# A change to a kernel

A Trainium2 kernel in Tile for eight cores. Each change is traced through the code before it is run; then its result is given, and at the end why.

## The inputs

From the reference program:

~~~python
kernel_name = 'mk_adaln_d1_jaxref_r8_25ebad'
~~~

The reference program's inputs, by name, type and shape, before any split over the cores:

~~~text
L0_attn_hidden_states: bfloat16 [8, 256, 256]
L0_attn_Wq: bfloat16 [256, 256]
L0_attn_Wk: bfloat16 [64, 256]
L0_attn_Wv: bfloat16 [64, 256]
L0_attn_Wo: bfloat16 [256, 256]
L0_ffn_gate_w: bfloat16 [16, 256]
L0_ffn_expert_bias: bfloat16 [16]
L0_ffn_w1: bfloat16 [16, 256, 176]
L0_ffn_w2: bfloat16 [16, 176, 256]
L0_ffn_w3: bfloat16 [16, 256, 176]
L0_ffn_sw1: bfloat16 [256, 352]
L0_ffn_sw2: bfloat16 [352, 256]
L0_ffn_sw3: bfloat16 [256, 352]
L0_c: bfloat16 [8, 256]
L0_wmod: bfloat16 [256, 1536]
~~~

## The kernel

This version passes the check below.

~~~python
import numpy as np
import ml_dtypes
import concourse.bass as bass
from concourse import mybir
from concourse.libnrt import PhysicalAddress, get_dma_mask_from_physical, logical_to_physical_core_id
BF = mybir.dt.bfloat16
F32 = mybir.dt.float32
AF = mybir.ActivationFunctionType
OP = mybir.AluOpType
AX = mybir.AxisListType
EIGHT = ("core_a", "core_b", "hbm")
def input_shard_spec():
    return {
        "L0_attn_hidden_states": (EIGHT, None, None),
        "L0_c": (EIGHT, None),
    }
def _rope_tables():
    inv = (1.0 / np.float32(1000000.0) ** (np.arange(0, 32, 2, dtype=np.float32) / np.float32(32))).astype(np.float32)
    fr = np.arange(256, dtype=np.float32)[:, None] * inv[None, :]
    cos = np.concatenate([np.cos(fr), np.cos(fr)], 1)
    sin = np.concatenate([-np.sin(fr), np.sin(fr)], 1)
    t = np.stack([cos, sin], 1).astype(np.float32)
    return np.ascontiguousarray(t.reshape(2, 128, 2, 32).transpose(1, 0, 2, 3).reshape(128, 128))
NEG = -30000.0
C_ID, C_MA, C_MB, C_B20, C_B21, C_L, C_F = range(7)
def _consts():
    c = np.zeros((128, 8, 128), np.float32)
    c[:, C_ID] = np.eye(128)
    r = np.arange(128) % 64
    w = np.arange(128)
    c[:, C_MA] = np.where(w[None] <= r[:, None], 0.0, NEG)
    c[:, C_MB] = np.where((w[None] >= r[:, None] + 1) & (w[None] <= r[:, None] + 64), 0.0, NEG)
    t = np.arange(128)
    b20 = np.zeros((128, 128))
    b20[t[64:], t[64:] - 64] = 1
    b20[:64, 0] = 1
    b21 = np.zeros((128, 128))
    b21[t[:64], t[:64] + 64] = 1
    b21[64:, 0] = 1
    c[:, C_B20] = b20
    c[:, C_B21] = b21
    c[:, C_L, 127] = 1
    c[:, C_F, 0] = 1
    c[:64, 7, :64] = np.eye(64)
    c[64:, 7, 64:] = np.eye(64) - np.kron(np.eye(2), np.full((32, 32), 1.0 / 32))
    return c.reshape(128, 8 * 128).astype(ml_dtypes.bfloat16)
def kernel(tc, ins, outs):
    nc = tc.nc
    out = outs[0]
    x_d = ins["L0_attn_hidden_states"]
    c_d = ins["L0_c"]
    V, S, G, T, SP = nc.vector, nc.scalar, nc.gpsimd, nc.tensor, nc.sync
    const_d = nc.inline_tensor(_consts(), name="k_consts")
    rope_d = nc.inline_tensor(_rope_tables(), name="k_rope")
    with tc.sbuf_pool(name="sb", bufs=1) as sb, tc.psum_pool(name="ps", bufs=1) as pp:
        def bank(n, shape, dt=F32, name="bank"):
            return pp.tile(shape, dt, tag=f"b{n}", name=name)
        def t(shape, dt, name):
            return sb.tile(shape, dt, name=name, tag=name)
        with tc.manual_schedule(engines={ET.PE, ET.Activation, ET.DVE, ET.Pool, ET.SP}):
            _body(tc, nc, ins, out, t, bank, sb, const_d, rope_d)
ET = mybir.EngineType
def _body(tc, nc, ins, out, t, bank, sb, const_d, rope_d):
    x_d = ins["L0_attn_hidden_states"]
    c_d = ins["L0_c"]
    V, S, G, T, SP = nc.vector, nc.scalar, nc.gpsimd, nc.tensor, nc.sync
    S.preload_act_table_set("exp_and_others")
    x = t([128, 2, 256], BF, "x")
    SP.dma_start(out=x[:], in_=x_d[0].rearrange("(t p) f -> p t f", p=128))
    wmod = t([128, 2, 1536], BF, "wmod")
    wmod_v = ins["L0_wmod"][:, :].rearrange("(p j) f -> p j f", p=128)
    SP.dma_start(out=wmod[:, :, 0:512], in_=wmod_v[:, :, 0:512])
    con = t([128, 7, 128], BF, "con")
    conv = const_d[:, :].rearrange("p (a b) -> p a b", a=8)
    idt = t([128, 128], BF, "idt")
    S.dma_start(out=idt[:], in_=conv[:, 0])
    idn = idt[:]
    cT = t([128, 2], BF, "cT")
    G.dma_start(out=cT[:], in_=c_d[0].rearrange("(p j) -> p j", p=128))
    wq = t([128, 2, 256], BF, "wq")
    SP.dma_start(out=wq[:], in_=ins["L0_attn_Wq"][:, :].rearrange("(t p) f -> p t f", p=128))
    wkv = t([128, 256], BF, "wkv")
    S.dma_start(out=wkv[0:64, :], in_=ins["L0_attn_Wk"][:, :])
    S.dma_start(out=wkv[64:128, :], in_=ins["L0_attn_Wv"][:, :])
    cen = t([128, 128], BF, "cen")
    SP.dma_start(out=cen[:], in_=conv[:, 7])
    rope = t([128, 2, 2, 32], F32, "rope")
    SP.dma_start(out=rope[:], in_=rope_d[:, :].rearrange("p (a b c) -> p a b c", a=2, b=2))
    SP.dma_start(out=con[:], in_=conv[:, 0:7])
    SP.dma_start(out=wmod[:, :, 512:1536], in_=wmod_v[:, :, 512:1536])
    wo = t([128, 2, 256], BF, "wo")
    SP.dma_start(out=wo[:], in_=ins["L0_attn_Wo"][:, :].rearrange("(t p) f -> p t f", p=128))
    gw = t([16, 256], BF, "gw")
    SP.dma_start(out=gw[:], in_=ins["L0_ffn_gate_w"][:, :])
    eb = t([128, 16], BF, "eb")
    SP.dma_start(out=eb[:], in_=ins["L0_ffn_expert_bias"][:].unsqueeze(0).to_broadcast([128, 16]))
    sw13 = t([128, 2, 2, 352], BF, "sw13")
    SP.dma_start(out=sw13[:, 0], in_=ins["L0_ffn_sw1"][:, :].rearrange("(j p) f -> p j f", p=128))
    SP.dma_start(out=sw13[:, 1], in_=ins["L0_ffn_sw3"][:, :].rearrange("(j p) f -> p j f", p=128))
    w13 = t([128, 2, 2, 16, 176], BF, "w13")
    for m, nm_ in ((0, "L0_ffn_w1"), (1, "L0_ffn_w3")):
        v = ins[nm_][:, :, :].rearrange("e (j p) i -> j p e i", p=128)
        for j in range(2):
            SP.dma_start(out=w13[:, m, j], in_=v[j])
    sw2 = t([128, 3, 256], BF, "sw2")
    SP.dma_start(out=sw2[:, 0:2], in_=ins["L0_ffn_sw2"][0:256, :].rearrange("(t p) d -> p t d", p=128))
    SP.dma_start(out=sw2[0:96, 2], in_=ins["L0_ffn_sw2"][256:352, :])
    w2 = t([128, 22, 256], BF, "w2")
    w2v = ins["L0_ffn_w2"][:, :, :].rearrange("e i d -> (e i) d").rearrange("(p t) d -> p t d", p=128)
    SP.dma_start(out=w2[:], in_=w2v)
    vn = t([128, 2, 2, 33], BF, "vn")
    G.memset(vn[:, :, :, 32:33], 1.0)
    g3 = t([128, 25, 256], BF, "g3")
    G.memset(g3[96:128, 24], 0.0)
    cmp = t([128, 2, 4, 4], F32, "cmp")
    G.memset(cmp[:], 0.0)
    mhalf = t([128, 1], F32, "mhalf")
    G.memset(mhalf[:], -0.5)
    def rsqrt(dst, v):
        G.tensor_scalar(dst, v, 1e-5, None, OP.add)
        G.tensor_tensor(dst, dst, mhalf[:, 0:1], OP.pow)
    st = t([128, 2, 6], F32, "st")
    mv = t([128, 2, 2], F32, "mv")
    rs = t([128, 2], F32, "rs")
    xh = t([128, 2, 256], BF, "xh")
    th = t([128, 2], F32, "th")
    S.activation(th[:], cT[:], AF.Tanh, scale=0.5)
    ch = t([128, 2], F32, "ch")
    scf = t([128, 2], F32, "scf")
    sc = t([128, 3, 2], BF, "sc")
    res = t([128, 2, 2], F32, "res")
    for tt in range(2):
        V.bn_stats(st[:, tt], x[:, tt])
    for tt in range(2):
        V.bn_aggr(mv[:, tt], st[:, tt])
        rsqrt(rs[:, tt:tt + 1], mv[:, tt, 1:2])
    V.tensor_scalar(ch[:], cT[:], 0.5, None, OP.mult)
    V.scalar_tensor_tensor(scf[:], th[:], 1.0, ch[:], OP.add, OP.mult)
    V.tensor_copy(sc[:, 0], scf[:])
    for tt in range(2):
        V.tensor_scalar(xh[:, tt], x[:, tt], mv[:, tt, 0:1], rs[:, tt:tt + 1], OP.subtract, OP.mult)
    G.tensor_tensor(res[:, 0], scf[:], sc[:, 0], OP.subtract)
    G.tensor_copy(sc[:, 1], res[:, 0])
    G.tensor_tensor(res[:, 1], res[:, 0], sc[:, 1], OP.subtract)
    G.tensor_copy(sc[:, 2], res[:, 1])
    scb = t([128, 3, 2, 128], BF, "scb")
    G.tensor_copy(scb[:], sc[:].unsqueeze(3).to_broadcast([128, 3, 2, 128]))
    wqkvT = t([128, 2, 384], BF, "wqkvT")
    wps = bank(1, [128, 2, 256], BF, name="wT_ps")
    wps2 = bank(6, [128, 2, 128], name="wT2_ps")
    for j in range(2):
        for ot in range(2):
            T.transpose(wps[:, j, ot * 128:(ot + 1) * 128], wq[:, ot, j * 128:(j + 1) * 128], idn)
    S.copy(wqkvT[:, :, 0:256], wps[:])
    mps = bank(0, [128, 4], name="mod_ps")
    for n in range(4):
        for k in range(2):
            T.matmul(mps[:, n:n + 1], wmod[:, k, n * 128:(n + 1) * 128], sc[:, 0, k:k + 1], start=(k == 0), stop=(k == 1))
    hps = []
    for tt in range(2):
        ps = [bank(n, [128, 128], BF, name="hT_ps") for n in ((2, 7), (3, 1))[tt]]
        hps.append(ps)
        for j in range(2):
            T.transpose(ps[j][:], xh[:, tt, j * 128:(j + 1) * 128], idn)
    for j in range(2):
        T.matmul(wps2[:, j], wkv[:, j * 128:(j + 1) * 128], cen[:], start=True, stop=True)
    S.copy(wqkvT[:, :, 256:384], wps2[:])
    sa = t([128, 2], F32, "sa")
    ca1 = t([128, 2], F32, "ca1")
    V.tensor_copy(sa[:], mps[:, 0:2])
    V.tensor_scalar(ca1[:], mps[:, 2:4], 1.0, None, OP.add)
    hT = t([128, 2, 256], BF, "hT")
    for tt in range(2):
        S.activation(hT[:, 1, tt * 128:(tt + 1) * 128], hps[tt][1][:], AF.Identity, bias=sa[:, 1:2], scale=ca1[:, 1:2])
        V.tensor_scalar(hT[:, 0, tt * 128:(tt + 1) * 128], hps[tt][0][:], ca1[:, 0:1], sa[:, 0:1], OP.mult, OP.add)
    qps = []
    for tt in range(2):
        qp = bank(4 + tt, [128, 384], name="qkv_ps")
        qps.append(qp)
        for j in range(2):
            T.matmul(qp[:], hT[:, j, tt * 128:(tt + 1) * 128], wqkvT[:, j], start=(j == 0), stop=(j == 1))
    m2 = bank(6, [128, 2, 3], name="ga_ps")
    for j in range(2):
        for k in range(2):
            T.matmul(m2[:, j], wmod[:, k, 512 + j * 128: 512 + (j + 1) * 128], sc[:, :, k], start=(k == 0), stop=(k == 1))
    gas = t([128, 2], F32, "gas")
    gaf = t([128, 2], F32, "gaf")
    gb = t([128, 256], F32, "gb")
    def floor_mag(eng, dst, g, shape, name):
        ab = t(shape, F32, name + "_ab")
        eng.tensor_scalar(ab[:], g[:], 0.25, -0.25, OP.max, OP.add)
        sn = t(shape, F32, name + "_sn")
        eng.tensor_scalar(sn[:], g[:], -0.25, None, OP.min)
        eng.tensor_tensor(ab[:], ab[:], sn[:], OP.add)
        eng.tensor_scalar(sn[:], g[:], 0.0, 0.5, OP.is_ge, OP.mult)
        eng.tensor_tensor(dst[:], ab[:], sn[:], OP.add)
    sps = []
    for i in range(4):
        sp = bank(i, [128, 4, 128], name="s_ps")
        sps.append(sp)
        T.matmul(sp[:, 1:4], idn, con[:, C_MB].unsqueeze(1).to_broadcast([128, 3, 128]), start=True, stop=False, skip_group_check=True)
        T.matmul(sp[:, 0], idn, con[:, C_MA], start=False, stop=False, skip_group_check=True)
    gb_ps = bank(7, [128, 256], name="gb_ps")
    for n in range(6):
        T.matmul(gb_ps[:], scb[:, n // 2, n % 2], wmod[:, n % 2, 1280:1536], start=(n == 0), stop=(n == 5))
    m3 = bank(6, [128, 4], name="mod2_ps")
    for n in range(4):
        for k in range(2):
            base = 768 + n * 128
            T.matmul(m3[:, n:n + 1], wmod[:, k, base: base + 128], sc[:, 0, k:k + 1], start=(k == 0), stop=(k == 1))
    qf = t([128, 2, 12, 32], F32, "qf")
    sq = t([128, 2, 12, 32], F32, "sq")
    for tt in range(2):
        S.copy(qf[:, tt].rearrange("p h d -> p (h d)"), qps[tt][:])
    for tt in range(2):
        S.activation(sq[:, tt], qf[:, tt], AF.Square)
    gb0 = t([128, 256], F32, "gb0")
    S.preload_act_table_set("sqrt_and_others")
    S.copy(gb0[:], gb_ps[:])
    ra = t([128, 2, 10, 32], F32, "ra")
    rb = t([128, 2, 10, 32], F32, "rb")
    rr = t([128, 2, 10, 32], F32, "rr")
    s1 = t([128, 2, 10], F32, "s1")
    s2 = t([128, 2, 12], F32, "s2")
    mq = t([128, 2, 12], F32, "mq")
    G.memset(mq[:], 0.0)
    eps6 = t([128, 1], F32, "eps6")
    G.memset(eps6[:], 1e-6)
    sdq = t([128, 2, 12], F32, "sdq")
    var = t([128, 2, 12], F32, "var")
    rq = t([128, 2, 12], F32, "rq")
    nb = t([128, 2, 2], F32, "nb")
    qs = t([128, 2, 4, 128], BF, "qs")
    qkT = t([128, 4, 256], BF, "qkT")
    dga = t([128, 2, 128], BF, "dga")
    def rope_mul(eng, tt, a, e):
        n = e - a
        eng.tensor_tensor(ra[:, tt, a:e], qf[:, tt, a:e], rope[:, tt, 0].unsqueeze(1).to_broadcast([128, n, 32]), OP.mult)
        for z in range(2):
            eng.tensor_tensor(rb[:, tt, a:e, z * 16:(z + 1) * 16], qf[:, tt, a:e, (1 - z) * 16:(2 - z) * 16],
                              rope[:, tt, 1, z * 16:(z + 1) * 16].unsqueeze(1).to_broadcast([128, n, 16]), OP.mult)
    def rope_add(eng, tt, a, e):
        eng.tensor_tensor(rr[:, tt, a:e], ra[:, tt, a:e], rb[:, tt, a:e], OP.add)
    def stats(tt):
        V.tensor_reduce(s2[:, tt], sq[:, tt], AX.X, OP.add)
        V.tensor_reduce(s1[:, tt], rr[:, tt], AX.X, OP.add)
    def stats2(tt):
        V.scalar_tensor_tensor(mq[:, tt, 0:10], s1[:, tt], 1.0 / 1024, s1[:, tt], OP.mult, OP.mult)
    def stats3(tt):
        V.scalar_tensor_tensor(var[:, tt], s2[:, tt], 1.0 / 32, mq[:, tt], OP.mult, OP.subtract)
        S.activation(sdq[:, tt], var[:, tt], AF.Sqrt, bias=eps6[:])
    def stats4(tt):
        V.reciprocal(rq[:, tt], sdq[:, tt])
        G.tensor_tensor(nb[:, tt], s1[:, tt, 8:10], rq[:, tt, 8:10], OP.mult)
        G.tensor_scalar(nb[:, tt], nb[:, tt], -1.0 / 32, None, OP.mult)
        G.tensor_tensor(vn[:, tt, :, 0:32], qf[:, tt, 10:12], rq[:, tt, 10:12].unsqueeze(2).to_broadcast([128, 2, 32]), OP.mult)
    def qnorm(tt):
        V.tensor_tensor(qs[:, tt, 0:2].rearrange("p a (h d) -> p (a h) d", d=32), rr[:, tt, 0:8],
                        rq[:, tt, 0:8].unsqueeze(2).to_broadcast([128, 8, 32]), OP.mult)
    def knorm(tt):
        for a in range(2):
            S.activation(qs[:, tt, 2 + a].rearrange("p (r d) -> p r d", d=32), rr[:, tt, 8 + a].unsqueeze(1).to_broadcast([128, 4, 32]),
                         AF.Identity, bias=nb[:, tt, a:a + 1], scale=rq[:, tt, 8 + a:9 + a])
    def knorm1():
        for a in range(2):
            V.tensor_scalar(qs[:, 1, 2 + a].rearrange("p (r d) -> p r d", d=32), rr[:, 1, 8 + a].unsqueeze(1).to_broadcast([128, 4, 32]),
                            rq[:, 1, 8 + a:9 + a], nb[:, 1, a:a + 1], OP.mult, OP.add)
    def qktrans(tt):
        pt = bank(4 + tt, [128, 4, 128], BF, name="qkT_ps")
        for a in range(4):
            T.transpose(pt[:, a], qs[:, tt, a], idn)
        V.tensor_copy(qkT[:, :, tt * 128:(tt + 1) * 128], pt[:])
    woT = t([128, 2, 256], BF, "woT")
    gT = t([128, 2, 16], BF, "gT")
    vw_ps = bank(7, [128, 4, 66], name="vw_ps")
    B = {(0, 0): C_ID, (0, 1): C_L, (1, 0): C_ID, (1, 1): C_F, (2, 0): C_B20, (2, 1): C_B21, (3, 0): C_F, (3, 1): C_ID}
    vw = t([128, 4, 66], BF, "vw")
    def emit_vw():
        for b in range(4):
            for tt in range(2):
                T.matmul(vw_ps[:, b], con[:, B[b, tt]], vn[:, tt].rearrange("p h d -> p (h d)"), start=(tt == 0), stop=(tt == 1))
        S.copy(vw[:], vw_ps[:])
    scl = 256.0 / (np.sqrt(32.0) * 30.0)
    x2 = t([128, 2, 256], F32, "x2")
    st2 = t([128, 2, 6], F32, "st2")
    mv2 = t([128, 2, 2], F32, "mv2")
    rs2 = t([128, 2], F32, "rs2")
    sd2 = t([128, 2], F32, "sd2")
    eps5 = t([128, 1], F32, "eps5")
    G.memset(eps5[:], 1e-5)
    xh2 = t([128, 2, 2, 128], BF, "xh2")
    h2T = t([128, 2, 256], BF, "h2T")
    attT = t([128, 2, 256], BF, "attT")
    on = t([128, 4, 4, 32], BF, "on")
    ths, mxs, tms, prs, pTps, pTs, ops = ({} for _ in range(7))
    def scores(u):
        hf, i = divmod(u, 4)
        for b in (2 * hf, 2 * hf + 1):
            k0 = (0, 0, 64, 128)[b]
            for hh in range(2):
                T.matmul(sps[i][hh * 64:(hh + 1) * 64, b], qkT[32 * i:32 * i + 32, hh, 64 * b:64 * b + 64],
                         qkT[32 * i:32 * i + 32, 2 + hh, k0:k0 + 128], start=False, stop=True, skip_group_check=True,
                         tile_position=(32 * i, 64 * hh))
    def tanh(u):
        hf, i = divmod(u, 4)
        ths[u] = t([128, 2, 128], F32, f"th{u}")
        S.activation(ths[u][:], sps[i][:, 2 * hf:2 * hf + 2], AF.Tanh, scale=float(scl))
    def vmax(u):
        mxs[u] = t([128, 2], F32, f"mx{u}")
        V.tensor_reduce(mxs[u][:], ths[u][:], AX.X, OP.max)
    def vsub(u):
        tms[u] = t([128, 2, 128], F32, f"tm{u}")
        V.tensor_tensor(tms[u][:], ths[u][:], mxs[u][:].unsqueeze(2).to_broadcast([128, 2, 128]), OP.subtract)
    def exp(u):
        prs[u] = t([128, 2, 128], BF, f"pr{u}")
        S.activation(prs[u][:], tms[u][:], AF.Exp, scale=30.0)
    def ptrans(u):
        pTps[u] = bank(4 + u % 2, [128, 2, 128], BF, name="pT_ps")
        for b in range(2):
            T.transpose(pTps[u][:, b], prs[u][:, b], idn)
    def pcopy(u):
        pTs[u] = t([128, 2, 128], BF, f"pT{u}")
        S.copy(pTs[u][:], pTps[u][:])
    def pv(u):
        hf, i = divmod(u, 4)
        ops[u] = bank(6 + u % 2, [128, 2, 33], name="o_ps")
        for b in range(2):
            for hh in range(2):
                T.matmul(ops[u][hh * 64:(hh + 1) * 64, b], pTs[u][:, b, hh * 64:(hh + 1) * 64], vw[:, 2 * hf + b, 33 * hh:33 * hh + 33],
                         start=True, stop=True, tile_position=(0, 64 * hh))
    rcs = {}
    def orecip(u):
        rcs[u] = t([128, 2], F32, f"rc{u}")
        V.reciprocal(rcs[u][:], ops[u][:, :, 32])
    def omul(u):
        hf, i = divmod(u, 4)
        V.tensor_tensor(on[:, 2 * hf:2 * hf + 2, i], ops[u][:, :, 0:32], rcs[u][:].unsqueeze(2).to_broadcast([128, 2, 32]), OP.mult)
    def post1(tt):
        otp = bank(tt, [128, 2, 128], BF, name="oT_ps")
        for b in range(2):
            T.transpose(otp[:, b], on[:, 2 * tt + b].rearrange("p i d -> p (i d)"), idn)
        V.tensor_copy(attT[:, :, tt * 128:(tt + 1) * 128].rearrange("p h (b r) -> p b h r", b=2), otp[:].rearrange("p b (h r) -> p b h r", h=2))
    xps = []
    for tt in range(2):
        xps.append(None)
    def post2a(tt):
        xps[tt] = bank(2 + tt, [128, 256], name="wo_ps")
        T.matmul(xps[tt][:], idn, x[:, tt], start=True, stop=False)
    def post2(tt):
        for j in range(2):
            T.matmul(xps[tt][:], attT[:, j, tt * 128:(tt + 1) * 128], woT[:, j], start=False, stop=(j == 1))
        V.bn_stats(st2[:, tt], xps[tt][:])
        V.bn_aggr(mv2[:, tt], st2[:, tt])
    def post2b(tt):
        S.activation(sd2[:, tt:tt + 1], mv2[:, tt, 1:2], AF.Sqrt, bias=eps5[:])
        V.reciprocal(rs2[:, tt:tt + 1], sd2[:, tt:tt + 1])
    def post3a(tt):
        V.tensor_scalar(xh2[:, tt].rearrange("p j q -> p (j q)"), xps[tt][:], mv2[:, tt, 0:1], rs2[:, tt:tt + 1], OP.subtract, OP.mult)
    def post3b(tt):
        ps = [bank(((0, 1), (4, 5))[tt][j], [128, 128], BF, name="h2T_ps") for j in range(2)]
        for j in range(2):
            T.transpose(ps[j][:], xh2[:, tt, j], idn)
        V.tensor_scalar(h2T[:, 0, tt * 128:(tt + 1) * 128], ps[0][:], cb1[:, 0:1], sb_[:, 0:1], OP.mult, OP.add)
        S.activation(h2T[:, 1, tt * 128:(tt + 1) * 128], ps[1][:], AF.Identity, bias=sb_[:, 1:2], scale=cb1[:, 1:2])
    wz = t([128, 512], BF, "wz")
    G.memset(wz[:], 0.0)
    def warm(n):
        ps = bank(7, [128, 512], name="warm_ps")
        for _ in range(n):
            T.matmul(ps[:], wz[:, 0:128], wz[:], start=True, stop=True)
    rope_mul(V, 0, 0, 8)
    rope_mul(G, 0, 8, 10)
    rope_add(V, 0, 0, 8)
    rope_add(G, 0, 8, 10)
    V.tensor_reduce(gas[:], m2[:], AX.X, OP.add)
    stats(0)
    rope_mul(G, 1, 8, 10)
    rope_add(G, 1, 8, 10)
    G.tensor_tensor(ra[:, 1, 0:8], qf[:, 1, 0:8], rope[:, 1, 0].unsqueeze(1).to_broadcast([128, 8, 32]), OP.mult)
    stats2(0)
    V.tensor_tensor(rb[:, 1, 0:8, 0:16], qf[:, 1, 0:8, 16:32], rope[:, 1, 1, 0:16].unsqueeze(1).to_broadcast([128, 8, 16]), OP.mult)
    stats3(0)
    V.tensor_tensor(rb[:, 1, 0:8, 16:32], qf[:, 1, 0:8, 0:16], rope[:, 1, 1, 16:32].unsqueeze(1).to_broadcast([128, 8, 16]), OP.mult)
    V.tensor_reduce(s2[:, 1], sq[:, 1], AX.X, OP.add)
    rope_add(V, 1, 0, 8)
    stats4(0)
    V.tensor_reduce(s1[:, 1], rr[:, 1], AX.X, OP.add)
    stats2(1)
    qnorm(0)
    knorm(0)
    stats3(1)
    S.preload_act_table_set("exp_and_others")
    qktrans(0)
    for u in range(4):
        scores(u)
    stats4(1)
    qnorm(1)
    knorm1()
    qktrans(1)
    sb_ = t([128, 2], F32, "sb_")
    cb1 = t([128, 2], F32, "cb1")
    V.tensor_copy(sb_[:], m3[:, 0:2])
    V.tensor_scalar(cb1[:], m3[:, 2:4], 1.0, None, OP.add)
    floor_mag(G, gaf, gas, [128, 2], "ga")
    for hb in range(2):
        G.tensor_scalar(dga[:, hb], idn, gaf[:, hb:hb + 1], None, OP.mult)
    floor_mag(G, gb, gb0, [128, 256], "gb")
    tanh(0)
    tanh(1)
    vmax(0)
    vmax(1)
    vsub(0)
    emit_vw()
    wops = bank(6, [128, 2, 256], name="woT_ps")
    for j in range(2):
        for hb in range(2):
            T.matmul(wops[:, j, hb * 128:(hb + 1) * 128], wo[:, hb, j * 128:(j + 1) * 128], dga[:, hb], start=True, stop=True)
    gps = bank(4, [128, 2, 16], BF, name="gT_ps")
    for j in range(2):
        T.transpose(gps[:, j], gw[:, j * 128:(j + 1) * 128], idn[0:16, 0:16])
    V.tensor_copy(gT[:], gps[:])
    exp(0)
    vsub(1)
    for k in range(2, 11):
        if k < 8:
            tanh(k)
        if k - 1 < 8:
            exp(k - 1)
        if k - 2 < 8:
            ptrans(k - 2)
            pcopy(k - 2)
        if k == 2:
            S.copy(woT[:], wops[:])
        if k < 8:
            vmax(k)
        if 0 <= k - 3 < 8:
            pv(k - 3)
            orecip(k - 3)
        if k < 8:
            vsub(k)
        if 0 <= k - 3 < 8:
            omul(k - 3)
        if 4 <= k + 2 < 8:
            scores(k + 2)
        if k == 7:
            post1(0)
        if k == 8:
            post2a(0)
            post2(0)
    S.preload_act_table_set("sqrt_and_others")
    post2a(1)
    post1(1)
    post2b(0)
    post3a(0)
    post2(1)
    post3b(0)
    post2b(1)
    S.preload_act_table_set("silu_and_others")
    post3a(1)
    warm(4)
    post3b(1)
    warm(1)
    order = [22, 23, 24] + list(range(22))
    pairs = [order[i:i + 2] for i in range(0, 25, 2)]
    NP = len(pairs)
    def lhs(m, j, ft):
        if ft < 22:
            return w13[:, m, j].rearrange("p e (q t) -> p (e q) t", t=22)[:, :, ft]
        lo = (ft - 22) * 128
        return sw13[:, m, j, lo:min(lo + 128, 352)]
    cwB = t([128, 256], BF, "cwB")
    ph = {}
    def gemm1(p):
        a, b = bank(2 * (p % 3), [128, 2, 256], name="h1_ps"), bank(2 * (p % 3) + 1, [128, 2, 256], name="h3_ps")
        ph[p] = (a, b)
        for m in range(2):
            for q, ft in enumerate(pairs[p]):
                M = 96 if ft == 24 else 128
                for j in range(2):
                    T.matmul(ph[p][m][0:M, q], lhs(m, j, ft), h2T[:, j], start=(j == 0), stop=(j == 1))
    sls, h3s = {}, {}
    def act1(p):
        n = len(pairs[p])
        sls[p] = sb.tile([128, 2, 256], BF, name="sl", tag="sl", bufs=6)
        h3s[p] = sb.tile([128, 2, 256], BF, name="h3s", tag="h3s", bufs=6)
        a, b = ph[p]
        for (M, q0, q1) in segs(p):
            S.activation(sls[p][0:M, q0:q1], a[0:M, q0:q1], AF.Silu)
        for (M, q0, q1) in segs(p):
            S.copy(h3s[p][0:M, q0:q1], b[0:M, q0:q1])
    def segs(p):
        if 24 in pairs[p]:
            return [(96 if ft == 24 else 128, q, q + 1) for q, ft in enumerate(pairs[p])]
        return [(128, 0, len(pairs[p]))]
    def prod(p):
        for (M, q0, q1) in segs(p):
            f0 = pairs[p][q0]
            V.tensor_tensor(g3[0:M, f0:f0 + q1 - q0], sls[p][0:M, q0:q1], h3s[p][0:M, q0:q1], OP.mult)
    def cwmul(p):
        for q, ft in enumerate(pairs[p]):
            if ft < 22:
                V.tensor_tensor(g3[:, ft], g3[:, ft], cwB[:], OP.mult)
    yps = [None, None]
    cnt = [0, 0]
    def gemm2(p, tt):
        if yps[tt] is None:
            yps[tt] = bank(6 + tt, [128, 256], name="y_ps")
        for ft in pairs[p]:
            M = 96 if ft == 24 else 128
            rhs = w2[:, ft] if ft < 22 else sw2[0:M, ft - 22]
            T.matmul(yps[tt][:], g3[0:M, ft, tt * 128:(tt + 1) * 128], rhs, start=(cnt[tt] == 0), stop=(cnt[tt] == 24))
            cnt[tt] += 1
    every = []
    for tt in range(2):
        every.append(t([128, 8, 256], BF, f"every{tt}"))
        G.memset(every[tt][:], 0.0)
    lg = bank(6, [128, 2, 16], name="lg_ps")
    for tt in range(2):
        for j in range(2):
            T.matmul(lg[:, tt], h2T[:, j, tt * 128:(tt + 1) * 128], gT[:, j], start=(j == 0), stop=(j == 1))
    tg = t([128, 2, 16], F32, "tg")
    S.activation(tg[:], lg[:], AF.Tanh, scale=0.5)
    for tt in range(2):
        S.copy(x2[:, tt], xps[tt][:])
    for p in range(4):
        gemm1(p)
        act1(p)
    sg = t([128, 2, 16], F32, "sg")
    V.tensor_scalar(sg[:], tg[:], 0.5, 0.5, OP.mult, OP.add)
    sbi = t([128, 2, 16], F32, "sbi")
    V.tensor_tensor(sbi[:], sg[:], eb[:].unsqueeze(1).to_broadcast([128, 2, 16]), OP.add)
    gs = t([128, 2, 4], F32, "gs")
    V.tensor_reduce(gs[:], sbi[:].rearrange("p t (g e) -> p t g e", g=4), AX.X, OP.max)
    for g in range(4):
        if g > 0:
            V.tensor_tensor(cmp[:, :, g, 0:g], gs[:, :, 0:g], gs[:, :, g:g + 1].to_broadcast([128, 2, g]), OP.is_ge)
        if g < 3:
            V.tensor_tensor(cmp[:, :, g, g + 1:4], gs[:, :, g + 1:4], gs[:, :, g:g + 1].to_broadcast([128, 2, 3 - g]), OP.is_gt)
    rk = t([128, 2, 4], F32, "rk")
    V.tensor_reduce(rk[:], cmp[:], AX.X, OP.add)
    ng = t([128, 2, 4], F32, "ng")
    V.tensor_scalar(ng[:], rk[:], 1.5, -1e30, OP.is_ge, OP.mult)
    ms = t([128, 2, 16], F32, "ms")
    V.tensor_tensor(ms[:].rearrange("p t (g e) -> p t g e", g=4), sbi[:].rearrange("p t (g e) -> p t g e", g=4),
                    ng[:].unsqueeze(3).to_broadcast([128, 2, 4, 4]), OP.add)
    m8 = t([128, 2, 8], F32, "m8")
    sel = t([128, 2, 16], F32, "sel")
    for tt in range(2):
        V.max(m8[:, tt], ms[:, tt])
        V.tensor_scalar(sel[:, tt], ms[:, tt], m8[:, tt, 3:4], None, OP.is_ge)
    wu = t([128, 2, 16], F32, "wu")
    V.tensor_tensor(wu[:], sel[:], sg[:], OP.mult)
    ws = t([128, 2], F32, "ws")
    V.tensor_reduce(ws[:], wu[:], AX.X, OP.add)
    wr = t([128, 2], F32, "wr")
    V.reciprocal(wr[:], ws[:])
    cwx = t([128, 2, 16, 8], BF, "cwx")
    for tt in range(2):
        V.tensor_scalar(cwx[:, tt], wu[:, tt].unsqueeze(2).to_broadcast([128, 16, 8]), wr[:, tt:tt + 1], None, OP.mult)
    cw_ps = bank(7, [128, 256], name="cw_ps")
    for tt in range(2):
        T.matmul(cw_ps[:, tt * 128:(tt + 1) * 128], cwx[:, tt].rearrange("p e r -> p (e r)"), idn, start=True, stop=True)
    prod(0)
    V.tensor_copy(cwB[:], cw_ps[:])
    for p in range(4, NP):
        gemm1(p)
        act1(p)
        if p >= 5:
            gemm2(p - 5, 0)
        prod(p - 3)
        cwmul(p - 3)
    for p in range(NP - 3, NP):
        prod(p)
        cwmul(p)
    for p in range(NP - 5, NP):
        gemm2(p, 0)
    with tc.collective(replica_groups=[list(range(8))], shared_outs=[e[:] for e in every], sems=2) as cc:
        for tt in range(2):
            if tt == 1:
                for p in range(NP):
                    gemm2(p, 1)
            yg = t([128, 256], F32, f"yg{tt}")
            V.tensor_tensor(yg[:], yps[tt][:], gb[:], OP.mult)
            mine = t([128, 256], BF, f"mine{tt}")
            V.tensor_tensor(mine[:], yg[:], x2[:, tt], OP.add)
            for arm in tc.SwitchCoreId([ET.Pool]):
                rank = arm.logical % 8
                base = arm.logical - rank
                phys = [logical_to_physical_core_id(base + r, arm.node_id_4) for r in range(8)]
                masks = [get_dma_mask_from_physical(p, phys[0]) for p in phys]
                to = PhysicalAddress.from_phys(phys[0])
                cc.remote_dma(every[tt][:, rank], mine[:], remote_sem=cc.sems[tt], pid=to.pnc, routing_id=to.rid,
                              dma_engine_mask=masks[rank])
                if rank == 0:
                    cc.wait_inc(cc.sems[tt], sum(bin(m).count("1") for m in masks), acquire=[every[tt][:]])
            SP.dma_start(out=out[:, tt * 128:(tt + 1) * 128, :].rearrange("r p f -> p r f"), in_=every[tt][:])
~~~

## The check

Each version is built for the chip and then run in the instruction-level simulator with its race detector on. The run must end, and the outputs must be finite and agree with the reference within bounds. A version can fail by a data race, a semaphore race, a deadlock, NaN or inf, wrong values, a read of memory that it has not written, or a refusal by the build. The simulator fills memory that was never written with NaN and refuses most reads of bytes that still belong to an earlier tile. Tile gives a tile its slot at its first write; tiles of one tag take their slots in the order in which the code first writes them, while other ready work may be reordered; a deadlock over slots is found when the kernel is built.

## Change 1, to the kernel above

~~~diff
--- before.py
+++ after.py
@@ -187,13 +187,18 @@
     gaf = t([128, 2], F32, "gaf")
     gb = t([128, 256], F32, "gb")
     def floor_mag(eng, dst, g, shape, name):
+        for f in floor_steps(eng, dst, g, shape, name):
+            f()
+    def floor_steps(eng, dst, g, shape, name):
         ab = t(shape, F32, name + "_ab")
-        eng.tensor_scalar(ab[:], g[:], 0.25, -0.25, OP.max, OP.add)
         sn = t(shape, F32, name + "_sn")
-        eng.tensor_scalar(sn[:], g[:], -0.25, None, OP.min)
-        eng.tensor_tensor(ab[:], ab[:], sn[:], OP.add)
-        eng.tensor_scalar(sn[:], g[:], 0.0, 0.5, OP.is_ge, OP.mult)
-        eng.tensor_tensor(dst[:], ab[:], sn[:], OP.add)
+        return [
+            lambda: eng.tensor_scalar(ab[:], g[:], 0.25, -0.25, OP.max, OP.add),
+            lambda: eng.tensor_scalar(sn[:], g[:], -0.25, None, OP.min),
+            lambda: eng.tensor_tensor(ab[:], ab[:], sn[:], OP.add),
+            lambda: eng.tensor_scalar(sn[:], g[:], 0.0, 0.5, OP.is_ge, OP.mult),
+            lambda: eng.tensor_tensor(dst[:], ab[:], sn[:], OP.add),
+        ]
     sps = []
     for i in range(4):
         sp = bank(i, [128, 4, 128], name="s_ps")
@@ -259,17 +264,15 @@
                         rq[:, tt, 0:8].unsqueeze(2).to_broadcast([128, 8, 32]), OP.mult)
     def knorm(tt):
         for a in range(2):
-            S.activation(qs[:, tt, 2 + a].rearrange("p (r d) -> p r d", d=32), rr[:, tt, 8 + a].unsqueeze(1).to_broadcast([128, 4, 32]),
-                         AF.Identity, bias=nb[:, tt, a:a + 1], scale=rq[:, tt, 8 + a:9 + a])
-    def knorm1():
-        for a in range(2):
-            V.tensor_scalar(qs[:, 1, 2 + a].rearrange("p (r d) -> p r d", d=32), rr[:, 1, 8 + a].unsqueeze(1).to_broadcast([128, 4, 32]),
-                            rq[:, 1, 8 + a:9 + a], nb[:, 1, a:a + 1], OP.mult, OP.add)
+            V.tensor_scalar(qs[:, tt, 2 + a].rearrange("p (r d) -> p r d", d=32), rr[:, tt, 8 + a].unsqueeze(1).to_broadcast([128, 4, 32]),
+                            rq[:, tt, 8 + a:9 + a], nb[:, tt, a:a + 1], OP.mult, OP.add)
+    qTp = {}
     def qktrans(tt):
-        pt = bank(4 + tt, [128, 4, 128], BF, name="qkT_ps")
+        qTp[tt] = bank(4 + tt, [128, 4, 128], BF, name="qkT_ps")
         for a in range(4):
-            T.transpose(pt[:, a], qs[:, tt, a], idn)
-        V.tensor_copy(qkT[:, :, tt * 128:(tt + 1) * 128], pt[:])
+            T.transpose(qTp[tt][:, a], qs[:, tt, a], idn)
+    def qkcopy(tt):
+        V.tensor_copy(qkT[:, :, tt * 128:(tt + 1) * 128], qTp[tt][:])
     woT = t([128, 2, 256], BF, "woT")
     gT = t([128, 2, 16], BF, "gT")
     vw_ps = bank(7, [128, 4, 66], name="vw_ps")
@@ -308,9 +311,9 @@
     def vmax(u):
         mxs[u] = t([128, 2], F32, f"mx{u}")
         V.tensor_reduce(mxs[u][:], ths[u][:], AX.X, OP.max)
-    def vsub(u):
+    def vsub(u, eng=V):
         tms[u] = t([128, 2, 128], F32, f"tm{u}")
-        V.tensor_tensor(tms[u][:], ths[u][:], mxs[u][:].unsqueeze(2).to_broadcast([128, 2, 128]), OP.subtract)
+        eng.tensor_tensor(tms[u][:], ths[u][:], mxs[u][:].unsqueeze(2).to_broadcast([128, 2, 128]), OP.subtract)
     def exp(u):
         prs[u] = t([128, 2, 128], BF, f"pr{u}")
         S.activation(prs[u][:], tms[u][:], AF.Exp, scale=30.0)
@@ -387,40 +390,39 @@
     V.tensor_reduce(s1[:, 1], rr[:, 1], AX.X, OP.add)
     stats2(1)
     qnorm(0)
-    knorm(0)
     stats3(1)
     S.preload_act_table_set("exp_and_others")
+    knorm(0)
     qktrans(0)
+    stats4(1)
+    qkcopy(0)
     for u in range(4):
         scores(u)
-    stats4(1)
     qnorm(1)
-    knorm1()
+    knorm(1)
     qktrans(1)
     sb_ = t([128, 2], F32, "sb_")
     cb1 = t([128, 2], F32, "cb1")
-    V.tensor_copy(sb_[:], m3[:, 0:2])
-    V.tensor_scalar(cb1[:], m3[:, 2:4], 1.0, None, OP.add)
-    floor_mag(G, gaf, gas, [128, 2], "ga")
-    for hb in range(2):
-        G.tensor_scalar(dga[:, hb], idn, gaf[:, hb:hb + 1], None, OP.mult)
-    floor_mag(G, gb, gb0, [128, 256], "gb")
     tanh(0)
     tanh(1)
     vmax(0)
     vmax(1)
     vsub(0)
     emit_vw()
-    wops = bank(6, [128, 2, 256], name="woT_ps")
-    for j in range(2):
-        for hb in range(2):
-            T.matmul(wops[:, j, hb * 128:(hb + 1) * 128], wo[:, hb, j * 128:(j + 1) * 128], dga[:, hb], start=True, stop=True)
-    gps = bank(4, [128, 2, 16], BF, name="gT_ps")
-    for j in range(2):
-        T.transpose(gps[:, j], gw[:, j * 128:(j + 1) * 128], idn[0:16, 0:16])
-    V.tensor_copy(gT[:], gps[:])
+    qkcopy(1)
     exp(0)
     vsub(1)
+    floor_mag(G, gaf, gas, [128, 2], "ga")
+    for hb in range(2):
+        G.tensor_scalar(dga[:, hb], idn, gaf[:, hb:hb + 1], None, OP.mult)
+    gbs = floor_steps(G, gb, gb0, [128, 256], "gb")
+    wops = []
+    def wo_trans():
+        wops.append(bank(7, [128, 2, 256], name="woT_ps"))
+        for j in range(2):
+            for hb in range(2):
+                T.matmul(wops[0][:, j, hb * 128:(hb + 1) * 128], wo[:, hb, j * 128:(j + 1) * 128], dga[:, hb], start=True, stop=True)
+        S.copy(woT[:], wops[0][:])
     for k in range(2, 11):
         if k < 8:
             tanh(k)
@@ -429,24 +431,37 @@
         if k - 2 < 8:
             ptrans(k - 2)
             pcopy(k - 2)
-        if k == 2:
-            S.copy(woT[:], wops[:])
         if k < 8:
             vmax(k)
         if 0 <= k - 3 < 8:
             pv(k - 3)
             orecip(k - 3)
         if k < 8:
-            vsub(k)
+            vsub(k, G if k in (2, 4, 6) else V)
+            if k in (2, 4, 6):
+                for _ in range(2):
+                    if gbs:
+                        gbs.pop(0)()
         if 0 <= k - 3 < 8:
             omul(k - 3)
         if 4 <= k + 2 < 8:
             scores(k + 2)
+        if k == 2:
+            V.tensor_copy(sb_[:], m3[:, 0:2])
+            V.tensor_scalar(cb1[:], m3[:, 2:4], 1.0, None, OP.add)
+        if k == 4:
+            wo_trans()
         if k == 7:
             post1(0)
         if k == 8:
             post2a(0)
             post2(0)
+    gps = bank(6, [128, 2, 16], BF, name="gT_ps")
+    for j in range(2):
+        T.transpose(gps[:, j], gw[:, j * 128:(j + 1) * 128], idn[0:16, 0:16])
+    while gbs:
+        gbs.pop(0)()
+    S.copy(gT[:], gps[:])
     S.preload_act_table_set("sqrt_and_others")
     post2a(1)
     post1(1)
@@ -510,10 +525,15 @@
             rhs = w2[:, ft] if ft < 22 else sw2[0:M, ft - 22]
             T.matmul(yps[tt][:], g3[0:M, ft, tt * 128:(tt + 1) * 128], rhs, start=(cnt[tt] == 0), stop=(cnt[tt] == 24))
             cnt[tt] += 1
-    every = []
-    for tt in range(2):
-        every.append(t([128, 8, 256], BF, f"every{tt}"))
-        G.memset(every[tt][:], 0.0)
+    every = [[t([128, 3 + g, 256], BF, f"every{tt}{g}") for g in range(2)] for tt in range(2)]
+    for pair in every:
+        for e in pair:
+            G.memset(e[:], 0.0)
+    for n in range(3):
+        M = 96 if n == 2 else 128
+        G.tensor_tensor(sw2[0:M, n], sw2[0:M, n], gb[0:M], OP.mult)
+    for n in range(22):
+        G.tensor_tensor(w2[:, n], w2[:, n], gb[:], OP.mult)
     lg = bank(6, [128, 2, 16], name="lg_ps")
     for tt in range(2):
         for j in range(2):
@@ -574,23 +594,29 @@
         cwmul(p)
     for p in range(NP - 5, NP):
         gemm2(p, 0)
-    with tc.collective(replica_groups=[list(range(8))], shared_outs=[e[:] for e in every], sems=2) as cc:
+    with tc.collective(replica_groups=[list(range(8))], shared_outs=[e[:] for pair in every for e in pair], sems=4) as cc:
         for tt in range(2):
             if tt == 1:
                 for p in range(NP):
                     gemm2(p, 1)
-            yg = t([128, 256], F32, f"yg{tt}")
-            V.tensor_tensor(yg[:], yps[tt][:], gb[:], OP.mult)
             mine = t([128, 256], BF, f"mine{tt}")
-            V.tensor_tensor(mine[:], yg[:], x2[:, tt], OP.add)
+            V.tensor_tensor(mine[:], yps[tt][:], x2[:, tt], OP.add)
+            rows = out[:, tt * 128:(tt + 1) * 128, :].rearrange("r p f -> p r f")
+            SP.dma_start(out=rows[:, 0], in_=mine[:])
             for arm in tc.SwitchCoreId([ET.Pool]):
                 rank = arm.logical % 8
                 base = arm.logical - rank
                 phys = [logical_to_physical_core_id(base + r, arm.node_id_4) for r in range(8)]
                 masks = [get_dma_mask_from_physical(p, phys[0]) for p in phys]
                 to = PhysicalAddress.from_phys(phys[0])
-                cc.remote_dma(every[tt][:, rank], mine[:], remote_sem=cc.sems[tt], pid=to.pnc, routing_id=to.rid,
-                              dma_engine_mask=masks[rank])
-                if rank == 0:
-                    cc.wait_inc(cc.sems[tt], sum(bin(m).count("1") for m in masks), acquire=[every[tt][:]])
-            SP.dma_start(out=out[:, tt * 128:(tt + 1) * 128, :].rearrange("r p f -> p r f"), in_=every[tt][:])
+                if rank:
+                    g, slot = (0, rank - 1) if rank < 4 else (1, rank - 4)
+                    cc.remote_dma(every[tt][g][:, slot], mine[:], remote_sem=cc.sems[2 * tt + g], pid=to.pnc, routing_id=to.rid,
+                                  dma_engine_mask=masks[rank])
+                else:
+                    if tt == 0:
+                        cc.wait_entry_barrier(synchronizes=[])
+                    for g, (lo, hi) in enumerate(((1, 4), (4, 8))):
+                        cc.wait_inc(cc.sems[2 * tt + g], sum(bin(m).count("1") for m in masks[lo:hi]), acquire=[every[tt][g][:]])
+            for g, (lo, hi) in enumerate(((1, 4), (4, 8))):
+                SP.dma_start(out=rows[:, lo:hi], in_=every[tt][g][:])
~~~

### Trace

1. The diff, hunk by hunk.
 - `floor_mag` is split into `floor_steps`, five lambdas over `ab`, `sn`, `g`, `dst`.
 - `knorm` moves from `S.activation` to `V.tensor_scalar` for both `tt`; `knorm1` goes. `qktrans` loses its copy, which becomes `qkcopy`; banks 4 and 5, `qkT`.
 - `vsub` gets an engine argument; `tms`.
 - Middle section: new order of `knorm(0)`, `stats4(1)`, `qkcopy`; `sb_`/`cb1` reads of `m3` (bank 6) move to k=2; the `ga` floor and `dga` move after `vsub(1)`; `woT_ps` moves from bank 6 to bank 7 at k=4; `gT_ps` moves from bank 4 to bank 6 after the loop.
 - Loop: `vsub` runs on G for k=2, 4, 6, with up to two `gbs` steps after each.
 - `every` becomes four tiles, [128,3,256] and [128,4,256] per `tt`; G multiplies `sw2` and `w2` by `gb` in place.
 - Collective: four semaphores, rank 0 sends nothing and calls `cc.wait_entry_barrier(synchronizes=[])`, `yg` goes, `rows[:, 0]` is stored from `mine`.

2. `floor_steps`. Are the lambdas bound to the right tiles? Each call has its own `ab`, `sn`, `dst`, `g`, so the "ga" and "gb" closures are separate. `gbs` has five entries: k=2 pops two, k=4 pops two, k=6 pops one behind `if gbs`. The order max, min, add, is_ge, add is kept. The later `while gbs` finds nothing. `gb0` was written by `S.copy(gb0[:], gb_ps[:])` long before. All five run on G and touch SBUF only.

3. `knorm(0)` on V. It reads `rr[:, 0, 8+a]`, `rq` and `nb[:, 0]`. `stats4(0)` writes `rq` on V and `nb` on G before it in the code. The arithmetic, `rr*rq + nb`, equals the activation's `scale*in + bias`. The two scalars are both F32 and so share a dtype, as the Trainium skill's page on scalar operands for the Vector engine requires of two pointer scalars. All operands start at partition 0. V now runs `qnorm(0)`, `stats3(1)`, `knorm(0)`, and none of these waits on a later V instruction.

4. `stats4(1)` before `qkcopy(0)`. V's reciprocal waits for S's Sqrt on `var[:, 1]`, produced by `stats3(1)` earlier on V. S has no `knorm` in between, so no cycle arises. `qkcopy(0)` waits for PE's four transposes of `qs[:, 0]`, which wait only on `qnorm(0)` and `knorm(0)`.

5. Does any score read `qkT` columns before they exist? `scores(0..3)` has hf=0, b=0 and 1: queries 0..127, keys 0..127. Only `qkcopy(0)` is needed, and it precedes them. `scores(4)`, at k=2, has b=2 and 3: queries 128..255, keys 64..255. `qkcopy(1)` is placed after `emit_vw()`, before the loop.

6. Can V's wait in `qkcopy(1)` form a cycle? V order: `knorm(1)`, `vmax(0)`, `vmax(1)`, `vsub(0)`, `qkcopy(1)`, `vsub(1)`. PE order: `scores(0..3)`, `qktrans(1)`, `emit_vw`. `vmax(0)` needs `tanh(0)`, which needs `scores(0)`, which needs `qkcopy(0)`. `qktrans(1)` needs `knorm(1)`, before `vmax(0)` on V. S runs `tanh(0)`, `tanh(1)`, the `vw` copy, `exp(0)`. Every edge points backward in code order.

7. Banks 4 and 5. Bank 4: `qkv_ps`, `qkT_ps`(0), then `pT_ps` for even u; `ptrans(0)` at k=2 follows `qkcopy(0)`. Bank 5: `ptrans(1)` at k=3 follows `qkcopy(1)`. The removed `gT_ps` freed bank 4 of one user and took its own copy along.

8. Bank 6. `mod2_ps` (`m3`) is now read at the end of k=2. The next bank 6 tile is `o_ps` of u=0, at k=3, because `0 <= k - 3` is false at k=2. So the reads precede the overwriting tile in code. V reaches them after `vmax(2)`, which needs `tanh(2)` and `scores(2)`, both early. Last trips: `pv(6)` at k=9 with `omul(6)` at k=9; `gT_ps` is written after k=10, then `S.copy(gT[:], gps[:])`, then `lg_ps`. From `mod2_ps` on, no slot is taken in code order while its earlier tile still has a reader to come.

9. Bank 7. `vw_ps` is read by `S.copy(vw[:], ...)`. `pv(1)` at k=4 writes `o_ps`; `orecip(1)` and `omul(1)` are also at k=4, before `wo_trans()`. `woT_ps` is [128,2,256] F32, exactly 2048 bytes. `S.copy(woT...)` is inside `wo_trans`, and `pv(3)` on bank 7 comes at k=6. `woT` is first read by `post2(0)` at k=8. `dga` was written on G before the loop. V reaches `omul(1)` through `vmax(4)`, `tanh(4)` and `scores(4)`, the last of them earlier on PE than `wo_trans`. No cycle.

10. `vsub` on G. `ths`, `mxs` and `tms` are all SBUF, so the skill's ban on Pool in PSUM is not met. `exp(2)` on S at k=3 waits for G at k=2, which waits for `vmax(2)`. G's preceding work, the `ga` floor and `dga`, needs `gas` from V, made long before. Partition-by-partition work reads the same partitions each core wrote.

11. Gate folded into `w2`. Is `gb` constant over partitions? `scb` broadcasts `sc` over 128 columns, so every row of `gb_ps` is equal and `gb[p, d]` depends on d alone. Then `(g3 @ w2)*gb` equals `g3 @ (w2*gb)`. `sw2[0:96, 2]` uses `gb[0:M]` with M=96, leaving unwritten rows untouched. One extra bf16 rounding per weight is added, about 2^-9 relative and averaged over the contraction; the product `mine` is rounded to bf16 anyway. All 25 tiles are multiplied once: n=0..2 and 0..21.

12. Order of those multiplies against `gemm2`. They come before the first `gemm2(0, 0)` in code, so Tile orders DMA, G, PE. G waits there on DMA and on `gb`, never on PE. Both `tt` halves use the scaled weights, and `yg` is gone from both.

13. `every`. Memory per partition falls from 8192 to 7168 bytes, and two `yg` tiles of 1024 go. Slots: ranks 1..3 give 0..2 in g=0, ranks 4..7 give 0..3 in g=1. Shapes match `rows[:, 1:4]` and `rows[:, 4:8]`. All four tiles are cleared first, so the other ranks' stores read defined zeros.

14. Semaphores. Index `2*tt+g` gives 0, 1, 2, 3, each with one wait. Senders 1..3 add the set bits of `masks[rank]`; the wait sums `masks[1:4]`, and `masks[4:8]` for g=1. Rank 0 is neither sender nor counted. A wait is met only by the full total, so no other combination meets it.

15. Entry barrier. Rank 0 no longer issues a remote DMA, and calls `cc.wait_entry_barrier(synchronizes=[])` once at tt=0. The empty list fits a rank that writes into no peer. Its inner workings are not printed; nothing visible contradicts it.

16. Row 0. On rank 0 `mine` goes to `rows[:, 0]`, disjoint from rows 1..7, on SP after V's write. On other ranks row 0 now holds `mine` rather than the zeros stored before; which ranks are compared is not printed, and the old zeros were no full result either. SP's wait for Pool at tt=0 blocks nothing that Pool needs for tt=0.

17. Forecast. No fault was found. The riskiest new accesses are the late read of `m3` in bank 6, closed by `pv(0)` coming only at k=3, and the rank 0 path through the barrier call, closed on counts by `masks[lo:hi]`. The remaining doubt lies in the collective's unseen rules and in the tolerance for the folded gate. A pass is expected.

Verdict before the run: it passes the check (chance of passing: 80 in 100).

### Result

The version passed the check.

## Why change 1 passed

A near version deadlocked:

~~~text
concourse.bass_interp.DeadlockException: Deadlock detected!
Tile o_ps_436 (needed by I-437, InstMatmult from kernel.py::332) is waiting for a slot of tag 'b6' of pool 'ps' (bufs=1); all of that tag's slots are held by mod2_ps_249.
If the tiles on a line above must be live at the same time, raise bufs= for their tag or give some of them another tag.
Core 0, ins I-438, InstMatmult from kernel.py::332 deadlocked waiting for instruction I-437, InstMatmult from kernel.py::332 to start in instruction I-438
Core 0, ins I-439, InstMatmult from kernel.py::332 deadlocked waiting for instruction I-438, InstMatmult from kernel.py::332 to start in instruction I-439
[cut]
~~~

From that version to this one:

~~~diff
--- before.py
+++ after.py
@@ -447,5 +447,5 @@
         if 4 <= k + 2 < 8:
             scores(k + 2)
-        if k == 3:
+        if k == 2:
             V.tensor_copy(sb_[:], m3[:, 0:2])
             V.tensor_scalar(cb1[:], m3[:, 2:4], 1.0, None, OP.add)
@@ -615,4 +615,6 @@
                                   dma_engine_mask=masks[rank])
                 else:
+                    if tt == 0:
+                        cc.wait_entry_barrier(synchronizes=[])
                     for g, (lo, hi) in enumerate(((1, 4), (4, 8))):
                         cc.wait_inc(cc.sems[2 * tt + g], sum(bin(m).count("1") for m in masks[lo:hi]), acquire=[every[tt][g][:]])
~~~

The place most easily broken is PSUM tag `b6`, whose pool has `bufs=1`. `m3` (`mod2_ps`) holds that slot until its last readers, `V.tensor_copy(sb_[:], m3[:, 0:2])` and the `cb1` line. The change moves those reads into the loop and moves `woT_ps` to bank 7, so the next `b6` tile is the `o_ps` of `pv(0)`, written at k=3. Under `if k == 2:` both reads end the trip before it.

The near version had `if k == 3:`. At k=3 `pv(0)` and `orecip(0)` come earlier in the trip than the reads. `tc.manual_schedule` lists all five engines, and the deadlock shows that the reads were not moved ahead: `pv(0)` on PE waits for the slot, `orecip(0)` on VectorE waits for `pv(0)`, and the reads that would free the slot stand behind `orecip(0)`. The message names the pair: `o_ps_436` waits for `b6`, held by `mod2_ps_249`.

The deciding rule comes from the message and the code: a single slot passes on only after its old tile's last reader. In the earlier passing kernel the reads stood before `woT_ps` took bank 6.

The near version also lacked `cc.wait_entry_barrier(synchronizes=[])`. The part of the message shown says nothing of it, and no version with only that line missing is shown.

On a chip. No chip run of this version is shown, and a pass in the simulator leaves that open.

The trace in hindsight. The forecast was right. Step 8 decided it: `m3` is read at the end of k=2, and `pv(0)` first takes bank 6 at k=3; step 17 names that same access as one of the two riskiest. The recount agrees on `gbs` (2+2+1), the `every` bytes (7168 against 8192), the 25 weight tiles and the keys 64..255. No step's conclusion is false. Step 16's "SP's wait for Pool" is loose: `cc.wait_inc` holds no engine, and it is the store reading `every` that waits for the count. Step 15 rested on the barrier call's unprinted workings, and step 16 on which ranks are compared. The pass settles that the folded gate stays within the check's bounds and that the four-semaphore collective passes the simulator's detector.

To carry over. When reads of a PSUM tile move later into a software-pipelined loop, find the first trip in which another tile takes the same single-slot tag. Under `tc.manual_schedule`, the reads must not stand, on their engine, behind an instruction that waits for that write, counting where each helper stands inside the trip; placing them before the write in code order is the simple way. Here `gas` is read from `m2` after the code writes `m3` into the same bank, safely, because nothing before that read on VectorE waits for `m3`.
